# Relational graph layer: normalised node messages, bucketed edges, weighted sums, residual

A Trainium2 kernel in raw Bass, and a series of changes to it. Each change is traced through the code, then its result is given.

In the first phase the vector and tensor engines rank edges in chunks of `TC` = 32 columns, and Pool scatters their records into one stream per block of 128 `src` nodes. In the same steps each node block is normalised, projected and multiplied by 16 relation matrices, and the messages are stored to `Z`. The chain on `s["nt"]` turns bucket sizes into tile counts, and matmuls with `upto16` turn these into running semaphore totals in `ROWI`. In the second phase Pool gathers 32 to 36 tiles of 128 message rows per bucket into `Gbuf[par]`, the vector engine builds weighted one-hot matrices, `aggregate` sums them into `bank[2]`, and `finish` applies the ReLU and adds `X`. Counting semaphores order all engines, and a flag `bad` selects a slower general path when a bucket or window overflows.

## The inputs

The reference program's inputs, by name, type and shape:

~~~text
x: float32 [6250, 128]
src: int32 [200000]
dst: int32 [200000]
edge_type_16: int32 [200000]
L0_gnn_tokeys: float32 [128, 128]
L0_gnn_toqueries: float32 [128, 128]
L0_gnn_relations: float32 [16, 128]
L0_gnn_comps: float32 [16, 16]
L0_gnn_bases_w: float32 [16, 128, 128]
~~~

## The kernel

This version passes the check below. Parts that the changes do not touch are left out, as marked.

~~~python
from contextlib import ExitStack
import concourse.bass as bass
from concourse import mybir
from concourse.alu_op_type import AluOpType as ALU
ACT = mybir.ActivationFunctionType
AX = mybir.AxisListType
F32 = mybir.dt.float32
F16 = mybir.dt.float16
BF16 = mybir.dt.bfloat16
I32 = mybir.dt.int32
P = 128
EMB = 128
EPS = 1e-5
def program(nc, x, src, dst, rel, tokeys, toqueries, relations, comps, bases_w, out):
    N = x.shape[0]
    E = src.shape[0]
    R = relations.shape[0]
    NBASE = comps.shape[1]
    assert R == 16 and NBASE == 16 and x.shape[1] == EMB
    NB = -(-N // P)
    LASTN = N - (NB - 1) * P
    EP = 125
    NCOL = E // EP
    TC = 32
    NCH = NCOL // TC
    assert E == EP * NCOL and NCOL == NCH * TC
    WIN = 128
    G = 36
    BCAP = G * P
    STRIDE = 2 * BCAP
    FLOOR = 32
    NREC = NB * STRIDE
    BIG = 2048.0
    SENT = N << 11
    ZROWS = N * R + 1
    Z = nc.dram_tensor("Z_messages", (ZROWS, EMB), F32, kind="Internal").ap()
    stream = nc.dram_tensor("bucket_streams", (NREC // P, P), F32, kind="Internal").ap()
    with ExitStack() as ctx:
        def sb(name, shape, dt):
            return ctx.enter_context(nc.sbuf_tensor(name, shape, dt))
        def sem(name):
            return ctx.enter_context(nc.semaphore(name))
        bank = [ctx.enter_context(nc.psum_tensor(f"bank{i}", [P, 512], F32)) for i in range(8)]
        arena = sb("arena", [P, 3 * G * EMB], F32)
        Q = P // NBASE
        bases = arena[:, 0:EMB * EMB // Q].rearrange("p (h j) -> p h j", j=EMB)
        Gbuf = [arena[:, p * G * EMB:(p + 1) * G * EMB].rearrange("p (k i) -> p k i", k=G) for p in range(2)]
        OW = arena[:, 2 * G * EMB:3 * G * EMB].rearrange("p (k n) -> p k n", k=G)
# ... lines 49 to 51 left out
        ZS = [stage[:, p * 2048:(p + 1) * 2048] for p in range(2)]
        OHS = [stage[0:EP, 4096 + p * 2048:4096 + (p + 1) * 2048].bitcast(F16)
               .rearrange("p (s t) -> p s t", s=WIN) for p in range(2)]
        OHN = [stage[:, p * G * 64:(p + 1) * G * 64].bitcast(BF16).rearrange("p (k n) -> p k n", k=G) for p in range(2)]
        HALF = NB * R // 2
        GCH = -(-NB * EMB // 512)
# ... lines 58 to 68 left out
        X = sb("X", [P, NB, EMB], F32)
# ... lines 70 to 87 left out
        OHB = [sb(f"OHB{p}", [EP, NB, TC], F16) for p in range(2)]
        SC = [sb(f"SC{p}", [EP, NB, TC], F16) for p in range(2)]
        PFS = sb("PFS", [EP, NB, TC], F16)
        M = sb("M", [EP, NB, TC], F16)
        COUNT = [sb(f"COUNT{p}", [NB, 1], F32) for p in range(2)]
        RK16 = sb("RK16", [EP, TC], F16)
        pay_all = sb("pay_all", [P, 2, TC * 2 * NB], F16)
        PAY = [pay_all[0:EP, p, :].rearrange("p (x b t) -> p x b t", t=TC, x=2) for p in range(2)]
        late = pay_all[:, :, :].rearrange("p a b -> p (a b)")
        ORT = late[:, 0:G // 2 * P].bitcast(BF16).rearrange("p (k e) -> p k e", e=P)
        BD = late[:, G // 2 * P:G // 2 * P + 2 * P].bitcast(BF16).rearrange("p (t n) -> p t n", t=2)
        own8 = late[:, G // 2 * P + 2 * P:G // 2 * P + 2 * P + 16 * P].bitcast(F32).rearrange("p (t n) -> p t n", t=8)
        DS = [sb(f"DS{p}", [P, 2 * NB], F32) for p in range(2)]
        REC = [sb(f"REC{p}", [NB, WIN], F32) for p in range(2)]
        POS = sb("POS", [NB, NCH + 1], F32)
        LIM = sb("LIM", [NB, 1], F32)
        POSI = sb("POSI", [NB, 1], I32)
        MX = sb("MX", [NB, 1], F32)
        IDXW = [sb(f"IDXW{p}", [NB, 1], I32) for p in range(2)]
        wload = sb("wload", [P, 2, EMB], F32)
        rload = sb("rload", [R, EMB + NBASE], F32)
        KQT = sb("KQT", [P, 2, EMB], F32)
# ... lines 110 to 112 left out
        QI = sb("QI", [P, 2], I32)
# ... lines 114 to 116 left out
        WT = sb("WT", [P, R, EMB], F32)
        H = sb("H", [P, EMB], F32)
        HT = [sb(f"HT{p}", [P, P], F32) for p in range(2)]
        SO = sb("SO", [P, 2 * P], F32)
        PR = [sb(f"PR{p}", [P, P], F32) for p in range(2)]
        V = sb("V", [P, NB, R], F32)
        zrow = sb("zrow", [1, EMB], F32)
        NT = sb("NT", [NB, 6], F32)
        NTI = sb("NTI", [NB, 2], I32)
        ROWI = sb("ROWI", [1, 3 * NB + 1], I32)
        upto16 = sb("upto16", [NB, NB], F32)
        PARI = sb("PARI", [NB, 2], I32)
        RL = [sb(f"RL{p}", [G, P], F32) for p in range(2)]
        RI = sb("RI", [P, G], I32)
        IDX = [sb(f"IDX{p}", [P, G], I32) for p in range(2)]
        NLI = sb("NLI", [P, 2, G], I32)
        NLF = sb("NLF", [P, G], BF16)
        INV = sb("INV", [P, G], F32)
        RRF = sb("RRF", [P, G], BF16)
        OHR = [sb(f"OHR{p}", [P, G, R], BF16) for p in range(2)]
        WC = sb("WC", [P, 6, P], F32)
        W3 = sb("W3", [P, 2, P], BF16)
        CX = sb("CX", [P, P], F32)
        VR = sb("VR", [P, 8, R], F32)
        ORD = sb("ORD", [P, G, 4, R], BF16)
        RS = sb("RS", [P, 8, R], F32)
# ... lines 143 to 145 left out
        O = [sb(f"O{p}", [P, EMB], F32) for p in range(2)]
# ... lines 147 to 165 left out
        def over_t(ap, n):
            return ap.unsqueeze(2).broadcast_to([ap.shape[0], ap.shape[1], n])
        def over_b(ap, n):
            return ap.unsqueeze(1).broadcast_to([ap.shape[0], n, ap.shape[1]])
        PIECES = [(48, 49, 2, 128), (0, 16, 1, 0), (16, 32, 7, 0), (32, 48, 0, 0)]
        NCOUNT = bank[2][0:NB, 192:193]
        iotaP = bank[4][:, 0:P]
        CNT = bank[3][:, 64:64 + P]
        VT = bank[3][:, 64 + P:64 + 2 * P]
        TPB = (5, 6, 7)
        LKB = ((0, 1), (6, 7))
        def run_steps(eng, step, last):
            for i in range(4):
                step(i, i % 2)
            with eng.Fori(2, (NB - 1) // 2) as j:
                step(j * 2, 0)
                step(j * 2 + 1, 1)
            for i in range(NB - 1, last + 1):
                step(i, i % 2)
        def dyn(i):
            return not isinstance(i, int)
        block = ctx.enter_context(nc.Block())
        @block.sync
        def _(sp):
# ... lines 190 to 202 left out
            def store_z(i, par, n=P):
                sp.wait_ge(s["z_sb"], i * 4 + 4)
                zr = Z[bass.ds(i * (P * R), n * R), :].rearrange("(p r) i -> p (r i)", r=R)
                sp.dma_start(zr, ZS[par][0:n, :]).then_inc(zst[par], 16)
# ... lines 207 to 213 left out
            with sp.If(bad < 1):
                def bucket(b, par):
                    if dyn(b) or b < NB:
                        if dyn(b) or b >= 2:
                            sp.wait_ge(s["rl_t"], b - 1)
                        sp.dma_start(RL[par][:, :], stream[bass.ds(b * (STRIDE // P), G), :]).then_inc(rl[par], 16)
                    if dyn(b) or b >= 2:
                        store_out(b - 2, par)
                def store_out(b, par, n=P):
                    sp.wait_ge(s["o"], b + 1)
                    sp.dma_start(out[bass.ds(b * P, n), :], O[par][0:n, :]).then_inc(ost[par], 16)
                bucket(0, 0)
                bucket(1, 1)
# ... lines 227 to 245 left out
        def _(pool):
            g = nc.gpsimd
            g.memset(X[:, NB - 1, :], 0.0)
            g.memset(zrow[:, :], 0.0)
            g.drain().then_inc(s["const"], 1)
            g.iota(iotaB[:], [[1, NB], [0, TC]], base=0, channel_multiplier=0, allow_small_or_imprecise_dtypes=True)
            g.iota(iotaS[:], [[1, WIN], [0, TC]], base=1, channel_multiplier=0, allow_small_or_imprecise_dtypes=True)
# ... lines 253 to 266 left out
            g.iota(POSI[:], [[0, 1]], base=0, channel_multiplier=STRIDE)
            g.drain().then_inc(s["const"], 1)
            pool.wait_ge(s["const"], 2)
            g.tensor_copy(POS[:, 0:1], POSI[:])
            g.memset(restart[:, :, 0:1], 0.0)
            for t, fill in ((identf, 1.0), (ident4k, 4096.0), (ident16, 1.0), (identb, 1.0)):
                g.affine_select(out=t[:], in_=t[:], compare_op=ALU.not_equal, fill=fill, base=0,
                                pattern=[[-1, P]], channel_multiplier=1)
            g.affine_select(out=spread[:], in_=spread[:], compare_op=ALU.not_equal, fill=1.0, base=0,
                            pattern=[[1, NBASE], [0, Q]], channel_multiplier=-1)
            g.affine_select(out=before16[:], in_=before16[:], compare_op=ALU.is_gt, fill=0.0, base=0,
                            pattern=[[1, EP]], channel_multiplier=-1)
            g.affine_select(out=upto16[:], in_=upto16[:], compare_op=ALU.is_ge, fill=0.0, base=0,
                            pattern=[[1, NB]], channel_multiplier=-1)
            g.drain().then_inc(s["const"], 1)
            pool.wait_ge(s["const"], 3)
            g.tensor_scalar_add(LIM[:], POS[:, 0:1], float(BCAP)).then_inc(s["const"], 1)
            def scatter(i, par):
                pool.wait_ge(s["rec_sb"], i + 1)
                pool.wait_ge(s["idxw"], i + 1)
                if dyn(i) or i >= 1:
                    pool.wait_ge(s["scat"], i * 16)
                pool.sem_inc(s["pool_go"], 1)
                g.indirect_dma_start(stream, bass.IndirectOffsetOnAxis(IDXW[par][:, 0:1], 1), REC[par][:], None)\
                    .then_inc(s["scat"], 16)
            def key_query(i, par):
                pool.wait_ge(s["so_sb"], i + 1)
                if dyn(i) or i >= 2:
                    pool.wait_ge(s["rec_mm"], i - 1)
                g.tensor_tensor(PR[par][:], SO[:, 0:P], SO[:, P:2 * P], ALU.mult).then_inc(s["prod"], 1)
            def step(i, par):
                if dyn(i) or 1 <= i <= NB:
                    key_query(i - 1, 1 - par)
                if dyn(i) or 2 <= i:
                    scatter(i - 2, par)
            run_steps(pool, step, NCH + 1)
            g.memset(marks, float(SENT)).then_inc(s["marks_sb"], 1)
            pool.wait_ge(s["marks_sb"], 1)
            pool.wait_ge(s["idxw"], NCH + 1)
            pool.wait_ge(s["scat"], NCH * 16)
            g.indirect_dma_start(stream.rearrange("(a k) p -> a (k p)", k=G),
                                 bass.IndirectOffsetOnAxis(IDXW[NCH % 2][:, 0:1], 1), marks, None)\
                .then_inc(s["marks_st"], 16)
            pool.wait_ge(zst[0], 16 * ((NB + 1) // 2))
            pool.wait_ge(zst[1], 16 * (NB // 2))
            pool.wait_ge(s["zrow"], 16)
            pool.wait_ge(s["nt_row"], 1)
            bad = pool.value_load(ROWI[0:1, 3 * NB:3 * NB + 1], min_val=0, max_val=16 * NB)
            with pool.If(bad < 1):
                def gather(b, par):
                    n = pool.value_load(ROWI[0:1, bass.ds(b, 1)], min_val=FLOOR, max_val=G)
                    pool.wait_ge(s["idx"], b + 1)
                    if dyn(b) or b >= 2:
                        pool.wait_ge(s["acc"], b - 1)
                    pool.sem_inc(s["pool_go"], 1)
                    def tile(k):
                        g.indirect_dma_start(Gbuf[par][:, k, :], None, Z, bass.IndirectOffsetOnAxis(IDX[par][:, k:k + 1], 0))\
                            .then_inc(gat[par], 16)
                    def tail(k):
                        with pool.If(n > k):
                            tile(k)
                            if k + 1 < G:
                                tail(k + 1)
                    for k in range(FLOOR):
                        tile(k)
                    tail(FLOOR)
                for p in range(2):
                    g.memset(Gbuf[p], 0.0).then_inc(s["marks_sb"], 1)
                pool.wait_ge(s["marks_sb"], 3)
                gather(0, 0)
                gather(1, 1)
                with pool.Fori(1, (NB - 1) // 2) as j:
                    gather(j * 2, 0)
                    gather(j * 2 + 1, 1)
                gather(NB - 1, 0)
            with pool.If(bad > 0):
                with pool.Fori(0, NCOL) as t:
                    pool.wait_ge(s["g_idx"], t + 1)
                    pool.sem_inc(s["pool_go"], 1)
                    g.indirect_dma_start(gen_rows, None, Z, bass.IndirectOffsetOnAxis(gen_idx, 0))\
                        .then_inc(s["g_rows"], 16)
        @block.vector
        def _(dve):
            v = nc.vector
            cnt = {}
            def chain(ins, name):
                cnt[name] = cnt.get(name, 0) + 1
                ins.then_inc(s[name], 1)
                dve.wait_ge(s[name], cnt[name])
            dve.wait_ge(s["edges_in"], 48)
            SRC, DST, REL, A, B = raw
# ... lines 358 to 360 left out
            chain(v.tensor_scalar(SRC, DST, 1, None, ALU.logical_shift_right), "edge")
            v.tensor_scalar(hi16[:], SRC, BIG, None, ALU.subtract).then_inc(s["edges_done"], 1)
            dve.wait_ge(s["edges_done"], 2)
            chain(v.tensor_scalar(A, REL, 7, None, ALU.logical_shift_left), "edge")
            chain(v.tensor_tensor(B, A, B, ALU.bitwise_or), "edge")
            chain(v.tensor_scalar(A, DST, 1, 11, ALU.bitwise_and, ALU.logical_shift_left), "edge")
            chain(v.tensor_tensor(B, A, B, ALU.bitwise_or), "edge")
            v.tensor_scalar(lo16[:], B, BIG, None, ALU.subtract).then_inc(s["edges_done"], 1)
            dve.wait_ge(s["edges_done"], 3)
            dve.wait_ge(s["const"], 4)
# ... lines 371 to 374 left out
            chain(v.tensor_copy(compsB[:], bank[5][:, 128:128 + R]), "edge")
            v.tensor_tensor(compsD[:], over_t(qmask[:], R), over_b(compsB[:], Q), ALU.mult).then_inc(s["comps_d"], 1)
            dve.wait_ge(s["x_in"], 32)
            for b in range(NB):
# ... lines 379 to 391 left out
            def bucket_onehot(i, par):
                if dyn(i) or i >= 2:
                    dve.wait_ge(s["m_sum"], i - 1)
                v.tensor_tensor(OHB[par][:], iotaB[:], over_b(q16[:, bass.ds(i * TC, TC)], NB), ALU.is_equal)\
                    .then_inc(s["ohb"], 1)
                dve.wait_ge(s["ohb"], i + 1)
                if dyn(i) or i >= 2:
                    dve.wait_ge(s["pf"], i * 4 - 4)
                v.tensor_tensor_scan(SC[par][:].rearrange("p b t -> p (b t)"),
                                     restart[:].rearrange("p b t -> p (b t)"),
                                     OHB[par][:].rearrange("p b t -> p (b t)"), 0.0, ALU.mult, ALU.add)\
                    .then_inc(s["scan"], 1)
            def payload(i, par):
                if dyn(i) or i >= 2:
                    dve.wait_ge(s["d_mm"], i - 1)
                for k, half in enumerate((hi16, lo16)):
                    v.tensor_tensor(PAY[par][:, k, :, :], OHB[par][:], over_b(half[:, bass.ds(i * TC, TC)], NB), ALU.mult)\
                        .then_inc(s["pay"], 1)
            def chunk_counts(i, par):
                dve.wait_ge(s["ncount"], i + 1)
                if dyn(i) or i >= 1:
                    dve.wait_ge(s["mx"], i)
                    dve.wait_ge(s["pos"], i)
                v.tensor_tensor(MX[:], COUNT[par][:], MX[:], ALU.max).then_inc(s["mx"], 1)
                v.scalar_tensor_tensor(out=POS[:, bass.ds(i + 1, 1)], in0=COUNT[par][:], scalar=POS[:, bass.ds(i, 1)],
                                       in1=LIM[:], op0=ALU.add, op1=ALU.min).then_inc(s["pos"], 1)
            def ranks(i, par):
                dve.wait_ge(s["pfread"], i * 4 + 4)
                if dyn(i) or i >= 1:
                    dve.wait_ge(s["m_sum"], i)
                v.tensor_tensor(M[:], PFS[:], OHB[par][:], ALU.mult).then_inc(s["own"], 1)
                dve.wait_ge(s["own"], i + 1)
                if dyn(i) or i >= 1:
                    dve.wait_ge(s["ohs"], i)
                with nc.allow_low_precision("whole numbers"):
                    v.tensor_reduce(RK16[:], M[:].rearrange("p b t -> p t b"), AX.X, ALU.add).then_inc(s["m_sum"], 1)
                dve.wait_ge(s["m_sum"], i + 1)
                if dyn(i) or i >= 2:
                    dve.wait_ge(s["d_mm"], i - 1)
                v.tensor_tensor(OHS[par][:], iotaS[:], over_b(RK16[:], WIN), ALU.is_equal).then_inc(s["ohs"], 1)
            def normalise(i):
                if dyn(i) or i >= 1:
                    dve.wait_ge(s["th"], i)
                v.tensor_scalar(H[:], X[:, bass.ds(i, 1), :].rearrange("p a i -> p (a i)"), mv[:, bass.ds(i, 1), 0],
                                rstd[:, bass.ds(i, 1)], ALU.subtract, ALU.mult).then_inc(s["h"], 1)
            def window_index(i, par):
                if dyn(i) or i >= 2:
                    dve.wait_ge(s["scat"], i * 16 - 16)
                v.tensor_copy(IDXW[par][:], POS[:, bass.ds(i, 1)]).then_inc(s["idxw"], 1)
            def step(i, par):
                if dyn(i) or 2 <= i:
# ... lines 443 to 452 left out
                    ranks(i, par)
            dve.wait_ge(s["varr"], NB)
            bucket_onehot(0, 0)
            run_steps(dve, step, NCH + 1)
            dve.wait_ge(s["pos"], NCH)
            dve.wait_ge(s["scat"], NCH * 16 - 16)
            v.tensor_copy(IDXW[NCH % 2][:], POS[:, NCH:NCH + 1]).then_inc(s["idxw"], 1)
            dve.wait_ge(s["mx"], NCH)
            chain(v.tensor_tensor(NT[:, 0:1], POS[:, NCH:NCH + 1], POS[:, 0:1], ALU.subtract), "nt")
            chain(v.tensor_scalar(NTI[:, 0:1], NT[:, 0:1], float(P - 1), None, ALU.add), "nt")
            chain(v.tensor_scalar(NTI[:, 1:2], NTI[:, 0:1], 7, None, ALU.logical_shift_right), "nt")
            chain(v.tensor_scalar(NT[:, 1:2], NTI[:, 1:2], float(FLOOR), None, ALU.max), "nt")
            chain(v.tensor_scalar(PARI[:, 1:2], PARI[:, 0:1], 1, None, ALU.bitwise_and), "nt")
            chain(v.tensor_tensor(NT[:, 3:4], NT[:, 1:2], PARI[:, 1:2], ALU.mult), "nt")
            chain(v.tensor_tensor(NT[:, 2:3], NT[:, 1:2], NT[:, 3:4], ALU.subtract), "nt")
            chain(v.tensor_scalar(NT[:, 4:5], MX[:], float(WIN), None, ALU.is_gt), "nt")
            chain(v.tensor_scalar(NT[:, 5:6], NT[:, 0:1], float(BCAP), None, ALU.is_ge), "nt")
            chain(v.tensor_tensor(NT[:, 4:5], NT[:, 4:5], NT[:, 5:6], ALU.max), "nt")
            dve.wait_ge(s["nt_mm"], 1)
            v.tensor_copy(ROWI[:], bank[3][0:1, 0:3 * NB + 1]).then_inc(s["nt_row"], 1)
            dve.wait_ge(s["nt_row"], 1)
            bad = dve.value_load(ROWI[0:1, 3 * NB:3 * NB + 1], min_val=0, max_val=16 * NB)
            with dve.If(bad < 1):
                def records(b):
                    dve.wait_ge(s["rl_t"], b + 1)
                    if dyn(b) or b >= 1:
                        dve.wait_ge(s["dec"], b * 2)
                        dve.wait_ge(s["idx"], b)
                    v.tensor_copy(RI[:], bank[3][:, 0:G]).then_inc(s["ri"], 1)
                def tables(b, par):
                    dve.wait_ge(s["ri"], b + 1)
                    if dyn(b) or b >= 1:
                        dve.wait_ge(s["rrf"], b)
                    v.tensor_scalar(NLI[:, 0, :], RI[:], 127, None, ALU.bitwise_and).then_inc(s["dec"], 1)
                    v.tensor_scalar(NLI[:, 1, :], RI[:], 7, R - 1, ALU.logical_shift_right, ALU.bitwise_and)\
                        .then_inc(s["dec"], 1)
                    v.tensor_scalar(INV[:], RI[:], float(SENT), float(R), ALU.is_ge, ALU.mult).then_inc(s["inv"], 1)
                    dve.wait_ge(s["dec"], b * 2 + 2)
                    dve.wait_ge(s["inv"], b + 1)
                    if dyn(b) or b >= 1:
                        dve.wait_ge(s["ohn"], b)
                        dve.wait_ge(s["ohr"], b)
                    v.tensor_copy(NLF[:], NLI[:, 0, :]).then_inc(s["nlf"], 1)
                    v.tensor_tensor(RRF[:], NLI[:, 1, :], INV[:], ALU.add).then_inc(s["rrf"], 1)
                    dve.wait_ge(s["nlf"], b + 1)
                    dve.wait_ge(s["rrf"], b + 1)
                    if dyn(b) or b >= 2:
                        dve.wait_ge(s["ow"], b * 9 - 9)
                        dve.wait_ge(s["ord"], b - 1)
                    v.tensor_tensor(OHR[par][:], over_b(iotaP[:, 0:R], G), over_t(RRF[:], R), ALU.is_equal)\
                        .then_inc(s["ohr"], 1)
                    v.tensor_tensor(OHN[par], over_b(iotaP, G), over_t(NLF[:], P), ALU.is_equal)\
                        .then_inc(s["ohn"], 1)
                def gather_index(b, par):
                    if dyn(b) or b >= 2:
                        dve.wait_ge(s["acc"], b - 1)
                    v.tensor_scalar(IDX[par][:], RI[:], 7, None, ALU.logical_shift_right).then_inc(s["idx"], 1)
                def own_counts(b):
                    dve.wait_ge(s["cnt"], b + 1)
                    if dyn(b) or b >= 1:
                        dve.wait_ge(s["cx"], b)
                    for h in range(2):
                        v.tensor_tensor(own8[:, 4 * h:4 * h + 4, :], bank[h][:, :].rearrange("p (t n) -> p t n", t=4),
                                        over_t(T8[:, 4 * h:4 * h + 4], P), ALU.mult).then_inc(s["cm"], 1)
                    dve.wait_ge(s["cm"], b * 2 + 2)
                    if dyn(b) or b >= 1:
                        dve.wait_ge(s["cs"], b)
                    v.tensor_copy(VR[:], V[:, bass.ds(b, 1), :].broadcast_to([P, 8, R])).then_inc(s["vr"], 1)
                    v.tensor_reduce(CX[:], own8.rearrange("p t n -> p n t"), AX.X, ALU.add).then_inc(s["cx"], 1)
                def weights(b, par):
                    dve.wait_ge(s["cs"], b + 1)
                    base = 10 * b
                    def link(ins, k):
                        ins.then_inc(s["w"], 1)
                        dve.wait_ge(s["w"], base + k)
                    link(v.tensor_scalar(WC[:, 0, :], CNT, 1.0, None, ALU.max), 1)
                    link(v.tensor_tensor(WC[:, 1, :], VT, WC[:, 0, :], ALU.mult), 2)
# ... lines 530 to 540 left out
                    for h in range(2):
                        half = slice(64 * h, 64 * h + 64)
                        v.scalar_tensor_tensor(out=BD[half, h, :], in0=W3[half, 0, :], scalar=X3[half, 0:1],
                                               in1=WC[half, 1, :], op0=ALU.mult, op1=ALU.add).then_inc(s["bd"], 1)
                def weighted_onehot(b, par):
                    if dyn(b) or b >= 1:
                        dve.wait_ge(s["acc"], b)
                    for k in range(5):
                        dve.wait_ge(s["lk"], b * 5 + k + 1)
                        for h in range(2 if k < 4 else 1):
                            n = 8 * k + 4 * h
                            v.tensor_tensor(OW[:, n:n + 4, :], OHN[par][:, n:n + 4, :],
                                            bank[LKB[k % 2][h]][:, :].rearrange("p (t n) -> p t n", t=4), ALU.mult)\
                                .then_inc(s["ow"], 1)
                def finish(b, par):
                    dve.wait_ge(s["acc"], b + 1)
                    if dyn(b) or b >= 2:
                        dve.wait_ge(ost[par], out_total(b))
                    v.scalar_tensor_tensor(out=O[par][:], in0=bank[2][:, 0:EMB], scalar=0.0,
                                           in1=X[:, bass.ds(b, 1), :].rearrange("p a i -> p (a i)"), op0=ALU.max, op1=ALU.add)\
                        .then_inc(s["o"], 1)
# ... lines 562 to 570 left out
                    if dyn(b) or 1 <= b:
                        finish(b - 1, 1 - par)
                    if dyn(b) or b + 1 < NB:
                        gather_index(b + 1, 1 - par)
                    if dyn(b) or b < NB:
                        weighted_onehot(b, par)
                stored = {}
                out_total = lambda b: stored["o"]
                for p in range(2):
                    dve.wait_ge(zst[p], 16 * ((NB + 1 - p) // 2))
                v.tensor_copy(iotaP, iotaN[:]).then_inc(s["iota_p"], 1)
                v.memset(BD[:], 0.0).then_inc(s["iota_p"], 1)
                identt = identf[:].rearrange("p (t r) -> p t r", r=R)
                v.tensor_reduce(CX[:, 0:R], identt.rearrange("p t r -> p r t"), AX.X, ALU.add).then_inc(s["masks"], 1)
                v.tensor_reduce(T8[:], identt, AX.X, ALU.add).then_inc(s["masks"], 1)
                dve.wait_ge(s["masks"], 2)
                v.tensor_copy(RS[:], over_b(CX[:, 0:R], 8)).then_inc(s["iota_p"], 1)
                v.tensor_tensor(X3[:], T8[:, 0:3], T8[:, 4:7], ALU.add).then_inc(s["iota_p"], 1)
                dve.wait_ge(s["iota_p"], 4)
                records(0)
                tables(0, 0)
                gather_index(0, 0)
                for b in range(2):
                    stepb(b, b, 0)
                with dve.Fori(1, (NB - 1) // 2) as j:
                    stepb(j * 2, 0, j * 16 - 16)
                    stepb(j * 2 + 1, 1, j * 16)
                for b in (NB - 1, NB):
                    stepb(b, b % 2, (b // 2 - 1 + b % 2) * 16)
            with dve.If(bad > 0):
                dve.wait_ge(s["marks_st"], 16)
# ... lines 602 to 610 left out
                dve.sem_inc(s["g_added"], 2)
                def masks(t, base):
                    v.tensor_scalar(gen_node, iotaN[0:EP, :], gen_nloc[:, bass.ds(t, 1)], None, ALU.is_equal)\
                        .then_inc(s["g_mask"], 1)
                    v.tensor_tensor(gen_bucket, iotaB[:, :, 0], q16[:, bass.ds(t, 1)].broadcast_to([EP, NB]), ALU.is_equal)\
                        .then_inc(s["g_mask"], 1)
                    v.tensor_scalar(gen_r, iotaN[0:EP, 0:R], gen_rel[:, bass.ds(t, 1)], None, ALU.is_equal)\
                        .then_inc(s["g_mask"], 1)
                    dve.wait_ge(s["g_mask"], base + 3)
                    v.tensor_tensor(gen_br, over_t(gen_bucket, R), over_b(gen_r, NB), ALU.mult).then_inc(s["g_mask"], 1)
                    dve.wait_ge(s["g_mask"], base + 4)
                with dve.Fori(0, NCOL) as t:
                    masks(t, t * 4)
# ... lines 624 to 633 left out
                with dve.Fori(0, NCOL) as t:
                    v.tensor_copy(gen_idx, raw[3][:, bass.ds(t, 1)]).then_inc(s["g_idx"], 1)
                    masks(t, t * 4 + 4 * NCOL)
                    dve.wait_ge(s["g_lk"], t + 1)
                    for k in range(2):
                        v.tensor_tensor(gen_picked[:, k * HALF:(k + 1) * HALF], bank[k][0:EP, 0:HALF],
                                        gen_br_flat[:, k * HALF:(k + 1) * HALF], ALU.mult).then_inc(s["g_own"], 1)
                    dve.wait_ge(s["g_own"], t * 4 + 2)
                    v.tensor_reduce(gen_we, gen_picked, AX.X, ALU.add).then_inc(s["g_own"], 1)
                    dve.wait_ge(s["g_own"], t * 4 + 3)
                    v.tensor_scalar(gen_bw, gen_bucket, gen_we, None, ALU.mult).then_inc(s["g_own"], 1)
                    dve.wait_ge(s["g_own"], t * 4 + 4)
                    dve.wait_ge(s["g_rows"], t * 16 + 16)
                    v.tensor_tensor(gen_msg, over_t(gen_bw, EMB), over_b(gen_rows, NB), ALU.mult).then_inc(s["g_msg"], 1)
                    for k in range(GCH):
                        dve.wait_ge(s["g_sum_mm"], t * GCH + k + 1)
                        n = min(512, NB * EMB - k * 512)
                        part = gen_acc[:, k * 512:k * 512 + n]
                        v.tensor_tensor(part, part, bank[2 + k % 2][:, 0:n], ALU.add).then_inc(s["g_added"], 1)
                    dve.wait_ge(s["g_added"], t * GCH + GCH + 2)
                v.scalar_tensor_tensor(out=X[:].rearrange("p b i -> p (b i)"), in0=gen_acc, scalar=0.0,
# ... lines 655 to 657 left out
        def _(act):
# ... lines 659 to 668 left out
            def relu_ht(i, par):
                act.wait_ge(s["th"], i + 1)
                if dyn(i) or i >= 2:
                    act.wait_ge(s["z_mm"], i * 4 - 4)
                a.activation(HT[par][:], bank[6][:, 0:P], ACT.Relu).then_inc(s["ht"], 1)
            def copy_prefix(i, par):
                for k, (b0, b1, pb, c0) in enumerate(PIECES):
                    act.wait_ge(s["pf"], i * 4 + k + 1)
                    if k == 0:
                        if dyn(i) or i >= 2:
                            act.wait_ge(s["mx"], i - 1)
                            act.wait_ge(s["pos"], i - 1)
                        a.copy(COUNT[par][:], NCOUNT).then_inc(s["ncount"], 1)
                        if dyn(i) or i >= 1:
                            act.wait_ge(s["own"], i)
                    a.copy(PFS[:, b0:b1, :].rearrange("p b t -> p (b t)"), bank[pb][0:EP, c0:c0 + (b1 - b0) * TC])\
                        .then_inc(s["pfread"], 1)
            def copy_so(i):
                act.wait_ge(s["so_mm"], i + 1)
                if dyn(i) or i >= 1:
                    act.wait_ge(s["prod"], i)
                a.copy(SO[:], bank[6][:, 0:2 * P]).then_inc(s["so_sb"], 1)
            def copy_d(i, par):
                act.wait_ge(s["d_mm"], i + 1)
                if dyn(i) or i >= 2:
                    act.wait_ge(s["rec_mm"], i - 1)
                a.copy(DS[par][:], bank[2][:, 0:2 * NB]).then_inc(s["d_sb"], 1)
            def copy_rec(i, par):
                act.wait_ge(s["rec_mm"], i + 1)
                if dyn(i) or i >= 2:
                    act.wait_ge(s["scat"], i * 16 - 16)
                a.activation(REC[par][:], bank[3][0:NB, 0:WIN], ACT.Copy, bias=BIG * 4097).then_inc(s["rec_sb"], 1)
                if dyn(i) or i < NB:
                    a.activation(V[:, bass.ds(i, 1), :].rearrange("p a r -> p (a r)"), bank[3][:, 256:256 + R],
                                 ACT.Exp, scale=1.0 / EMB).then_inc(s["v"], 1)
                else:
                    a.copy(stats[0:1, 0, 0:1], stats[0:1, 0, 1:2]).then_inc(s["v"], 1)
            def copy_z(i, par):
                for k in range(4):
                    act.wait_ge(s["z_mm"], i * 4 + k + 1)
                    if k == 0 and (dyn(i) or i >= 2):
                        act.wait_ge(zst[par], z_total(i))
                    a.copy(ZS[par][:, k * 512:(k + 1) * 512], bank[4 + k % 2][:, :]).then_inc(s["z_sb"], 1)
# ... lines 712 to 735 left out
            with act.If(bad < 1):
                def spread_relations(b, par):
                    act.wait_ge(s["ohr"], b + 1)
                    if dyn(b) or b >= 1:
                        act.wait_ge(s["tp"], b)
                    a.copy(ORD[:], OHR[par][:].unsqueeze(2).broadcast_to([P, G, 4, R])).then_inc(s["ord"], 1)
                def bucket(b, par):
                    act.wait_ge(s["tp"], b + 1)
                    if dyn(b) or b >= 1:
                        act.wait_ge(s["lk"], b * 5)
                    for k in range(3):
                        n = min(8, G // 2 - 8 * k)
                        a.copy(ORT[:, 8 * k:8 * k + n, :].rearrange("p k e -> p (k e)"),
                               bank[TPB[k]][:, :].bitcast(BF16)[:, 0:n * P]).then_inc(s["oht"], 1)
                    if dyn(b) or b + 1 < NB:
                        spread_relations(b + 1, 1 - par)
# ... lines 752 to 763 left out
        def _(pe):
# ... lines 765 to 767 left out
            t_.transpose(bank[4][:, 0:P], wload[:, 0, :], identf[:])
            t_.transpose(bank[4][:, P:2 * P], wload[:, 1, :], identf[:]).then_inc(s["kq_t"], 1)
            t_.transpose(bank[5][:, 0:R], rload[:, 0:EMB], identf[0:R, 0:R])
            t_.transpose(bank[5][0:NBASE, 64:64 + R], rload[:, EMB:EMB + NBASE], identf[0:R, 0:R])\
# ... lines 772 to 797 left out
            def transpose_h(i):
                pe.wait_ge(s["h"], i + 1)
                if dyn(i) or i >= 1:
                    pe.wait_ge(s["so_sb"], i)
                t_.transpose(bank[6][:, 0:P], H[:], identf[:]).then_inc(s["th"], 1)
            def compact(i, par):
                pe.wait_ge(s["ohs"], i + 1)
# ... lines 805 to 815 left out
            def keys_queries(i, par):
                pe.wait_ge(s["ht"], i + 1)
                t_.matmul(bank[6][:, 0:P], KQT[:, 0, :], HT[par][:], start=True, stop=True)
                t_.matmul(bank[6][:, P:2 * P], KQT[:, 1, :], HT[par][:], start=True, stop=True)\
                    .then_inc(s["so_mm"], 1)
            def messages(i, par):
                for k in range(4):
                    if dyn(i) or i >= 1 or k >= 2:
                        pe.wait_ge(s["z_sb"], i * 4 + k - 1)
                    t_.matmul(bank[4 + k % 2][:, :], HT[par][:], WT[:, 4 * k:4 * k + 4, :].rearrange("p r i -> p (r i)"),
                              start=True, stop=True).then_inc(s["z_mm"], 1)
            def records(i, par):
                pe.wait_ge(s["d_sb"], i + 1)
                if dyn(i) or i >= 1:
                    pe.wait_ge(s["rec_sb"], i)
                    pe.wait_ge(s["v"], i)
                if dyn(i) or i < NB:
                    pe.wait_ge(s["prod"], i + 1)
                    t_.matmul(bank[3][:, 256:256 + R], PR[par][:], relT[:], start=True, stop=True)
                t_.matmul(bank[3][0:NB, 0:WIN], DS[par][:, 0:NB], ident4k[:], start=True, stop=False)
                t_.matmul(bank[3][0:NB, 0:WIN], DS[par][:, NB:2 * NB], identf[:], start=False, stop=True)\
                    .then_inc(s["rec_mm"], 1)
# ... lines 838 to 840 left out
                if dyn(i) or i < NB:
                    transpose_h(i)
                if dyn(i) or 1 <= i <= NCH:
                    compact(i - 1, 1 - par)
                if dyn(i) or i < NB:
                    keys_queries(i, par)
                    messages(i, par)
                if dyn(i) or 2 <= i:
                    records(i - 2, par)
            run_steps(pe, step, NCH + 1)
            pe.wait_ge(s["rec_sb"], NCH)
            pe.wait_ge(s["v"], NCH)
            pe.wait_ge(s["nt"], 10)
            t_.matmul(bank[3][0:1, 0:NB], NT[:, 1:2], identf[0:NB, 0:NB], start=True, stop=True)
            for p in range(2):
                t_.matmul(bank[3][0:1, (1 + p) * NB:(2 + p) * NB], NT[:, 2 + p:3 + p], upto16[:], start=True, stop=True)
            t_.matmul(bank[3][0:1, 3 * NB:3 * NB + 1], NT[:, 4:5], upto16[:, NB - 1:NB], start=True, stop=True)\
                .then_inc(s["nt_mm"], 1)
            pe.wait_ge(s["nt_row"], 1)
            bad = pe.value_load(ROWI[0:1, 3 * NB:3 * NB + 1], min_val=0, max_val=16 * NB)
            with pe.If(bad < 1):
                def turn_records(b, par, rl_total):
                    pe.wait_ge(rl[par], rl_total)
                    if dyn(b) or b >= 1:
                        pe.wait_ge(s["ri"], b)
                    if dyn(b) or b >= 2:
                        pe.wait_ge(s["w"], b * 10 - 10)
                    pe.sem_inc(s["pe_go"], 1)
                    t_.transpose(bank[3][:, 0:G], RL[par][:], identf[0:G, 0:G]).then_inc(s["rl_t"], 1)
                def tables(b, par):
                    pe.wait_ge(s["ohn"], b + 1)
                    pe.wait_ge(s["ohr"], b + 1)
                    if dyn(b) or b >= 1:
                        pe.wait_ge(s["ow"], b * 9)
                    for k in range(9):
                        n = min(8, G - k // 2 * 8)
                        mm = t_.matmul(bank[k % 2][0:n * R, :],
                                       OHR[par][:, k // 2 * 8:k // 2 * 8 + n, :].rearrange("p k r -> p (k r)"),
                                       OHN[par][:, 4 * k:4 * k + 4, :].rearrange("p k n -> p (k n)"),
                                       start=(k < 2), stop=True, skip_group_check=True)
                    mm.then_inc(s["cnt"], 1)
                    if dyn(b) or b >= 1:
                        pe.wait_ge(s["oht"], b * 3)
                    pe.wait_ge(s["ord"], b + 1)
                    for k in range(G // 2):
                        mm = t_.transpose(bank[TPB[k // 8]][:, :].bitcast(BF16)[:, k % 8 * P:(k % 8 + 1) * P],
                                          ORD[:, 2 * k:2 * k + 2, :, :].rearrange("p k x r -> p (k x r)"), identb[:])
                    mm.then_inc(s["tp"], 1)
                def sum_counts(b):
                    pe.wait_ge(s["v"], NCH)
                    pe.wait_ge(s["cx"], b + 1)
                    if dyn(b) or b + 1 < NB:
                        pe.wait_ge(s["ri"], b + 2)
                    pe.wait_ge(s["vr"], b + 1)
                    t_.matmul(VT, VR[:].rearrange("p t r -> p (t r)"), identf[:], start=True, stop=True)
                    t_.matmul(CNT, RS[:].rearrange("p t r -> p (t r)"), CX[:], start=True, stop=True).then_inc(s["cs"], 1)
                def lookups(b):
                    pe.wait_ge(s["oht"], b * 3 + 3)
                    pe.wait_ge(s["bd"], b * 2 + 2)
                    for k in range(5):
                        if k >= 2:
                            pe.wait_ge(s["ow"], b * 9 + 2 * k - 2)
                        for m in range(4 if k < 4 else 2):
                            mm = t_.matmul(bank[LKB[k % 2][m // 2]][:, m % 2 * 2 * P:(m % 2 + 1) * 2 * P], ORT[:, 4 * k + m, :],
                                           BD[:].rearrange("p t n -> p (t n)"), start=(m % 2 == 0), stop=True,
                                           skip_group_check=True)
                        mm.then_inc(s["lk"], 1)
                def aggregate(b, par):
                    g_total = pe.value_load(ROWI[0:1, bass.ds(b + (1 + par) * NB, 1)], min_val=16 * FLOOR, max_val=16 * G * (NB + 1) // 2)
                    pe.wait_ge(s["ow"], b * 9 + 9)
                    pe.wait_ge(gat[par], g_total)
                    if dyn(b) or b >= 1:
                        pe.wait_ge(s["o"], b)
                    for k in range(G):
                        mm = t_.matmul(bank[2][:, 0:EMB], OW[:, k, :], Gbuf[par][:, k, :],
                                       start=(k == 0), stop=(k == G - 1))
                    mm.then_inc(s["acc"], 1)
                def stepb(b, par, rl_total):
                    if dyn(b) or b + 1 < NB:
                        turn_records(b + 1, 1 - par, rl_total)
                    if dyn(b) or b < NB:
                        tables(b, par)
                        sum_counts(b)
                    if dyn(b) or b >= 1:
                        aggregate(b - 1, 1 - par)
                    if dyn(b) or b < NB:
                        lookups(b)
# ... lines 928 to 935 left out
            with pe.If(bad > 0):
# ... lines 937 to 944 left out
                with pe.Fori(0, NCOL) as t:
                    pe.wait_ge(s["g_mask"], t * 4 + 4 * NCOL + 4)
                    t_.transpose(bank[6][:, 0:EP], gen_node, identf[0:EP, 0:EP]).then_inc(s["g_turn_mm"], 1)
                    pe.wait_ge(s["g_turned"], t + 1)
                    for k in range(2):
# ... lines 950 to 958 left out
_INS = ["x", "src", "dst", "edge_type_16", "L0_gnn_tokeys", "L0_gnn_toqueries", "L0_gnn_relations",
        "L0_gnn_comps", "L0_gnn_bases_w"]
def kernel(**inputs):
# ... lines 962 to 967 left out
    for name in _INS:
        a = _np.ascontiguousarray(inputs[name])
        arrays[f"in_{name}"] = a
        args.append(nc.dram_tensor(f"in_{name}", a.shape, _mybir.dt.from_np(a.dtype), kind="ExternalInput").ap())
    o = nc.dram_tensor("out_0", inputs["x"].shape, _mybir.dt.float32, kind="ExternalOutput").ap()
# ... lines 973 to 976 left out
~~~

## The check

Each version is built for the chip and then run in the instruction-level simulator with its race detector on. The run must end, and the outputs must be finite and agree with the reference within bounds. A version can fail by a data race (a PSUM bank conflict among them), a semaphore race, a deadlock, NaN or inf, wrong values, a read of memory that it has not written, or a refusal by the build. The simulator fills memory that was never written with NaN and refuses most reads of bytes that still belong to an earlier tile.

## Change 1, to the kernel above

~~~diff
--- before.py
+++ after.py
@@ -315,13 +315,22 @@
             with pool.If(bad < 1):
                 def gather(b, par):
                     n = pool.value_load(ROWI[0:1, bass.ds(b, 1)], min_val=FLOOR, max_val=G)
+                    landed = None
+                    if dyn(b) or b >= 1:
+                        landed = [pool.value_load(ROWI[0:1, bass.ds(b - 1 + (1 + q) * NB, 1)], min_val=16 * FLOOR // 2,
+                                                  max_val=16 * G // 2 * NB) for q in range(2)]
                     pool.wait_ge(s["idx"], b + 1)
                     if dyn(b) or b >= 2:
                         pool.wait_ge(s["acc"], b - 1)
                     pool.sem_inc(s["pool_go"], 1)
                     def tile(k):
+                        if landed is not None:
+                            pool.wait_ge(gat[k % 2], landed[k % 2] + 16 * (k // 2) if k >= 2 else landed[k % 2])
+                            pool.sem_inc(s["pool_go"], 1)
+                        elif k >= 2:
+                            pool.wait_ge(gat[k % 2], 16 * (k // 2))
                         g.indirect_dma_start(Gbuf[par][:, k, :], None, Z, bass.IndirectOffsetOnAxis(IDX[par][:, k:k + 1], 0))\
-                            .then_inc(gat[par], 16)
+                            .then_inc(gat[k % 2], 16)
                     def tail(k):
                         with pool.If(n > k):
                             tile(k)
@@ -462,8 +471,9 @@
             chain(v.tensor_scalar(NTI[:, 0:1], NT[:, 0:1], float(P - 1), None, ALU.add), "nt")
             chain(v.tensor_scalar(NTI[:, 1:2], NTI[:, 0:1], 7, None, ALU.logical_shift_right), "nt")
             chain(v.tensor_scalar(NT[:, 1:2], NTI[:, 1:2], float(FLOOR), None, ALU.max), "nt")
-            chain(v.tensor_scalar(PARI[:, 1:2], PARI[:, 0:1], 1, None, ALU.bitwise_and), "nt")
-            chain(v.tensor_tensor(NT[:, 3:4], NT[:, 1:2], PARI[:, 1:2], ALU.mult), "nt")
+            chain(v.tensor_copy(NTI[:, 0:1], NT[:, 1:2]), "nt")
+            chain(v.tensor_scalar(PARI[:, 1:2], NTI[:, 0:1], 1, None, ALU.logical_shift_right), "nt")
+            chain(v.tensor_copy(NT[:, 3:4], PARI[:, 1:2]), "nt")
             chain(v.tensor_tensor(NT[:, 2:3], NT[:, 1:2], NT[:, 3:4], ALU.subtract), "nt")
             chain(v.tensor_scalar(NT[:, 4:5], MX[:], float(WIN), None, ALU.is_gt), "nt")
             chain(v.tensor_scalar(NT[:, 5:6], NT[:, 0:1], float(BCAP), None, ALU.is_ge), "nt")
@@ -850,7 +860,7 @@
             run_steps(pe, step, NCH + 1)
             pe.wait_ge(s["rec_sb"], NCH)
             pe.wait_ge(s["v"], NCH)
-            pe.wait_ge(s["nt"], 10)
+            pe.wait_ge(s["nt"], 11)
             t_.matmul(bank[3][0:1, 0:NB], NT[:, 1:2], identf[0:NB, 0:NB], start=True, stop=True)
             for p in range(2):
                 t_.matmul(bank[3][0:1, (1 + p) * NB:(2 + p) * NB], NT[:, 2 + p:3 + p], upto16[:], start=True, stop=True)
@@ -906,9 +916,11 @@
                                            skip_group_check=True)
                         mm.then_inc(s["lk"], 1)
                 def aggregate(b, par):
-                    g_total = pe.value_load(ROWI[0:1, bass.ds(b + (1 + par) * NB, 1)], min_val=16 * FLOOR, max_val=16 * G * (NB + 1) // 2)
+                    landed = [pe.value_load(ROWI[0:1, bass.ds(b + (1 + q) * NB, 1)], min_val=16 * FLOOR // 2,
+                                            max_val=16 * G // 2 * NB) for q in range(2)]
                     pe.wait_ge(s["ow"], b * 9 + 9)
-                    pe.wait_ge(gat[par], g_total)
+                    for q in range(2):
+                        pe.wait_ge(gat[q], landed[q])
                     if dyn(b) or b >= 1:
                         pe.wait_ge(s["o"], b)
                     for k in range(G):
~~~

The change counts gathers on `gat[k % 2]`, makes each tile wait for the previous one of its parity, and has `aggregate` wait on both semaphores with totals from halved tile counts. Two things are to be checked: whether each wait in `tile` names a value that `gat[k % 2]` reaches only when all its earlier gathers have landed, and whether both `landed` totals match the tiles actually issued.

In `tile`, even tiles add 16 to `gat[0]` and odd tiles add 16 to `gat[1]`. Before tile `k`, this bucket has issued `k // 2` tiles of that parity, and earlier buckets contributed `landed[k % 2]`. The wait names `landed[k % 2] + 16 * (k // 2)`, or `16 * (k // 2)` in bucket 0, which is the sum of every increment issued on that semaphore so far. Each semaphore has at most one gather in flight, so no later gather can stand in for it.

A bucket issues 32 tiles plus `n - 32` through `tail`. `PARI[:, 1:2]` is `n >> 1`, the number of odd `k` below `n`, and `NT[:, 2:3]` is the number of even `k`. `upto16` sums them through bucket `b` at 16 per tile, so both totals match. Bucket `b + 1` adds to `gat[q]` only after its tile `q` has waited for bucket `b`'s total, so `aggregate` sees all of bucket `b`'s tiles in `Gbuf[par]`. The chain has eleven links, and `pe.wait_ge(s["nt"], 11)` covers the last.

Verdict: it passes the check.

Result: the version passed the check.

## Change 2, to the kernel above

~~~diff
--- before.py
+++ after.py
@@ -498,7 +498,7 @@
                     dve.wait_ge(s["rrf"], b + 1)
                     if dyn(b) or b >= 2:
                         dve.wait_ge(s["ow"], b * 9 - 9)
-                        dve.wait_ge(s["ord"], b - 1)
+                        dve.wait_ge(s["tp"], b - 1)
                     v.tensor_tensor(OHR[par][:], over_b(iotaP[:, 0:R], G), over_t(RRF[:], R), ALU.is_equal)\
                         .then_inc(s["ohr"], 1)
                     v.tensor_tensor(OHN[par], over_b(iotaP, G), over_t(NLF[:], P), ALU.is_equal)\
~~~

Before `tables` on the vector engine rewrites `OHR[par]` and `OHN[par]`, it now waits on `s["tp"]` where it waited on `s["ord"]`. Two things are to be checked: whether `s["tp"]` at `b - 1` implies that `spread_relations` has finished reading the `OHR[par]` of two buckets earlier, and whether the tensor engine can reach that count without anything the waiting `tables` has yet to produce.

`spread_relations` for bucket `b - 2` reads `OHR[par]` into `ORD` and raises `s["ord"]` to `b - 1`. On the tensor engine, `tables` for that bucket runs `pe.wait_ge(s["ord"], b + 1)` with its own index, so it waits for `b - 1` before its first transpose. Its last transpose raises `s["tp"]` to `b - 1`. That count therefore cannot appear until the copy out of `OHR[par]` has completed, and the new wait implies the old one.

The line before it, `dve.wait_ge(s["ow"], b * 9 - 9)`, already requires `weighted_onehot` of bucket `b - 2`, since each bucket gives 9 increments. The last of these waits for `s["lk"]` at `5 * (b - 1)`, and `lookups` waits for `s["oht"]` at `3 * (b - 1)`. The scalar engine's `bucket` makes those copies after `act.wait_ge(s["tp"], b + 1)`, which for bucket `b - 2` is `b - 1`. `s["tp"]` has thus reached the awaited count when the `s["ow"]` wait passes, so the new wait blocks nothing.

Verdict: it passes the check.

Result: the version passed the check.

## Change 3, on top of change 1

~~~diff
--- before.py
+++ after.py
@@ -860,7 +860,7 @@
             run_steps(pe, step, NCH + 1)
             pe.wait_ge(s["rec_sb"], NCH)
             pe.wait_ge(s["v"], NCH)
-            pe.wait_ge(s["nt"], 11)
+            pe.wait_ge(s["nt"], 10)
             t_.matmul(bank[3][0:1, 0:NB], NT[:, 1:2], identf[0:NB, 0:NB], start=True, stop=True)
             for p in range(2):
                 t_.matmul(bank[3][0:1, (1 + p) * NB:(2 + p) * NB], NT[:, 2 + p:3 + p], upto16[:], start=True, stop=True)
~~~

The change lowers the tensor engine's wait on `s["nt"]` from 11 to 10 ahead of the matmuls that read `NT`. Two things are to be checked: whether the columns `NT[:, 1:4]` are complete when `s["nt"]` reaches 10, and whether the last write of `NT[:, 4:5]` is ordered before the matmul that reads it into `bank[3]`.

Eleven calls of `chain` count on `s["nt"]`, and each holds the vector engine until its own increment. `NT[:, 1:2]` is link 4, `NT[:, 3:4]` is link 7 and `NT[:, 2:3]` is link 8. All three columns are complete when the count is 10, so the matmul with `identf` and the two with `upto16[:]` read finished values.

`NT[:, 4:5]` is written twice. Link 9 stores the comparison of `MX` with `WIN`, link 10 stores the capacity comparison in `NT[:, 5:6]`, and link 11 writes their maximum back to `NT[:, 4:5]`. Count 10 releases link 11 on the vector engine and, with this wait, also releases the tensor engine. The preceding waits on `s["rec_sb"]` and `s["v"]` count scalar-engine outputs and say nothing about link 11. The matmul of `NT[:, 4:5]` with `upto16[:, NB - 1:NB]` is therefore unordered against the write. It can sum the column as link 9 left it, and then `bad` misses a bucket that filled `BCAP`.

Verdict: it fails with a data race.

Result: the version failed with a data race.

~~~text
RaceCondition: Single-core race (core 0)
READ(NT) without proper synchronization with prior op WRITE(NT) which is DVE instruction #691, but this READ is only synchronized with DVE instructions through #690.
Prior Instruction I-2288 : DVE TensorTensor wait:S[s_nt]>=10 out=[dt.float32@NT_set+4:[[6, 49], [1, 1]]] in=[dt.float32@NT_set+4:[[6, 49], [1, 1]], dt.float32@NT_set+5:[[6, 49], [1, 1]]] op=AluOpType.max  update:S[s_nt]++1
Current Instruction I-4033 :  PE Matmult out=[dt.float32@bank3_set+147:[[512, 1], [1, 1]]] in=[dt.float32@upto16_set+48:[[49, 49], [1, 1]], dt.float32@NT_set+4:[[6, 49], [1, 1]]] start_tensor_calc=True stop_tensor_calc=True tile_size=(64, 32) tile_position=(0, 0)  update:S[s_nt_mm]++1
~~~

## Change 4, to the kernel above

~~~diff
--- before.py
+++ after.py
@@ -29,6 +29,7 @@
     BCAP = G * P
     STRIDE = 2 * BCAP
     FLOOR = 32
+    FLIGHT = 2
     NREC = NB * STRIDE
     BIG = 2048.0
     SENT = N << 11
@@ -315,11 +316,15 @@
             with pool.If(bad < 1):
                 def gather(b, par):
                     n = pool.value_load(ROWI[0:1, bass.ds(b, 1)], min_val=FLOOR, max_val=G)
+                    done = pool.value_load(ROWI[0:1, bass.ds(b + (1 + par) * NB, 1)], min_val=16 * FLOOR, max_val=16 * G * (NB + 1) // 2)
+                    first = done - n * 16
                     pool.wait_ge(s["idx"], b + 1)
                     if dyn(b) or b >= 2:
                         pool.wait_ge(s["acc"], b - 1)
                     pool.sem_inc(s["pool_go"], 1)
                     def tile(k):
+                        if k >= FLIGHT:
+                            pool.wait_ge(gat[par], first + 16 * (k - FLIGHT + 1))
                         g.indirect_dma_start(Gbuf[par][:, k, :], None, Z, bass.IndirectOffsetOnAxis(IDX[par][:, k:k + 1], 0))\
                             .then_inc(gat[par], 16)
                     def tail(k):
~~~

The change loads each bucket's running total, derives `first`, and makes every tile from the third on wait on `gat[par]`, with a window of `FLIGHT` gathers. Two things are to be checked: whether `first` equals the value of `gat[par]` before the bucket's first gather, and whether `gat[par]` at `first + 16 * (k - FLIGHT + 1)` proves that specific gathers have landed while another is in flight.

`upto16` keeps entries whose row index does not exceed the column, so the cell at `b + (1 + par) * NB` holds 16 per tile over the buckets of that parity, bucket `b` included. Subtracting `n * 16` leaves the buckets before it. For `b >= 2`, the wait on `s["acc"]` means `aggregate` of bucket `b - 2` has run, and that needed the same total on `gat[par]`. `first` is therefore the starting value, and it is 0 for bucket 0.

In bucket 0, tiles 0 and 1 start with no wait between them and each owes 16 to `gat[0]`. Tile 2 waits for `first + 16 * (2 - 2 + 1)`, which is 16. The Trainium skill's "DMA: Bandwidth & Descriptors" says 16 engines each post their own +1, so 8 from each of the two tiles make 16 with neither landed. The awaited value does not identify tile 0, which is a semaphore race. A chip's data would survive: each tile fills its own slice of `Gbuf[par]`, and `aggregate` awaits the full `g_total`.

Verdict: it fails with a semaphore race.

Result: the version failed with a semaphore race.

~~~text
SemaphoreRace: Pool (I-385) waits for semaphore $176 s_gat0 >= 16, which can be met by Pool (I-373) (incremented it to 16) and also by Pool (I-376) (incremented it to 32): on hardware the wait may pass after either.
~~~
